# First full version of the macaron block kernel: FFN, relative-position attention and FFN as five hand-synchronised engine programs

A Trainium2 kernel in raw Bass, reviewed for correctness before it was run.

## The reference

~~~python
import numpy as np
import jax
import jax.numpy as jnp
def _softmax(x, axis=-1):
    return jax.nn.softmax(x, axis=axis)
def _gelu(x):
    return jax.nn.gelu(x, approximate=True)
def _silu(x):
    return jax.nn.silu(x)
def _sigmoid(x):
    return jax.nn.sigmoid(x)
def _layernorm(x, axis=-1, eps=1e-05):
    m = jnp.mean(x, axis=axis, keepdims=True)
    v = jnp.var(x, axis=axis, keepdims=True)
    return (x - m) / jnp.sqrt(v + eps)
def _scatter_add(tgt, idx, src, axis=0):
    return tgt.at[idx].add(src)
def _segment_sum(src, seg, n):
    return jax.ops.segment_sum(src, seg, n)
kernel_name = 'mk_macaron_d1_jaxref_r8_5af665'
def setup_inputs(seed: int=0):
    np.random.seed(seed)
    _w = jnp.asarray
    def _L0_attn_setup():
        import jax, jax.numpy as jnp
        import numpy as np
        EMBED_DIM = 128
        NUM_HEADS = 16
        HEAD_DIM = EMBED_DIM // NUM_HEADS
        def _sinusoid_pos_emb(seq_len, dim):
            pos = jnp.arange(seq_len, dtype=jnp.float32)
            idx = jnp.arange(dim // 2, dtype=jnp.float32)
            inv_freq = 1.0 / 10000.0 ** (2.0 * idx / dim)
            ang = pos[:, None] * inv_freq[None, :]
            return jnp.concatenate([jnp.sin(ang), jnp.cos(ang)], axis=-1)
        def _relative_shift(x):
            b, h, s, _ = x.shape
            x = jnp.pad(x, ((0, 0), (0, 0), (0, 0), (1, 0)))
            x = x.reshape(b, h, s + 1, s)
            return x[:, :, 1:, :].reshape(b, h, s, s)
        key = jax.random.key(seed)
        ks = jax.random.split(key, 12)
        D = EMBED_DIM
        sc = 1.0 / np.sqrt(D)
        inp = {'x': jax.random.normal(ks[0], (2, 256, D), dtype=jnp.float32)}
        for i, name in enumerate(['Wq', 'Wk', 'Wv', 'Wp', 'Wo']):
            inp[name] = jax.random.normal(ks[1 + i], (D, D), dtype=jnp.float32) * sc
            inp['b' + name[1].lower()] = jnp.zeros((D,), dtype=jnp.float32)
        inp['u'] = jax.random.normal(ks[6], (1, NUM_HEADS, 1, HEAD_DIM), dtype=jnp.float32) * 0.05
        inp['v'] = jax.random.normal(ks[7], (1, NUM_HEADS, 1, HEAD_DIM), dtype=jnp.float32) * 0.05
        return inp
    _L0_attn_in = _L0_attn_setup()
    def _L0_ffn_setup():
        import jax, jax.numpy as jnp
        import numpy as np
        LN_EPS = 1e-05
        def layer_norm(x, g, b):
            mu = jnp.mean(x, axis=-1, keepdims=True)
            var = jnp.mean(jnp.square(x - mu), axis=-1, keepdims=True)
            return (x - mu) * jax.lax.rsqrt(var + LN_EPS) * g + b
        def ternary_quant(w):
            scale = 1.0 / jnp.clip(jnp.mean(jnp.abs(w)), 1e-05)
            wq = jnp.clip(jnp.round(w * scale), -1.0, 1.0) / scale
            return w + jax.lax.stop_gradient(wq - w)
        key = jax.random.key(seed)
        ks = jax.random.split(key, 3)
        dim, hidden = (128, 512)
        B, S = (8, 128)
        x = jax.random.normal(ks[0], (B, S, dim), dtype=jnp.float32)
        w1 = jax.random.normal(ks[1], (hidden, dim), dtype=jnp.float32) * 0.02
        w2 = jax.random.normal(ks[2], (dim, hidden), dtype=jnp.float32) * 0.02
        return {'x': x, 'ln1_g': jnp.ones((dim,), jnp.float32), 'ln1_b': jnp.zeros((dim,), jnp.float32), 'w1': w1, 'b1': jnp.zeros((hidden,), jnp.float32), 'ln2_g': jnp.ones((hidden,), jnp.float32), 'ln2_b': jnp.zeros((hidden,), jnp.float32), 'w2': w2, 'b2': jnp.zeros((dim,), jnp.float32)}
    _L0_ffn_in = _L0_ffn_setup()
    _d = {'L0_attn_x': _L0_attn_in['x'], 'L0_attn_Wq': _L0_attn_in['Wq'], 'L0_attn_bq': _L0_attn_in['bq'], 'L0_attn_Wk': _L0_attn_in['Wk'], 'L0_attn_bk': _L0_attn_in['bk'], 'L0_attn_Wv': _L0_attn_in['Wv'], 'L0_attn_bv': _L0_attn_in['bv'], 'L0_attn_Wp': _L0_attn_in['Wp'], 'L0_attn_bp': _L0_attn_in['bp'], 'L0_attn_Wo': _L0_attn_in['Wo'], 'L0_attn_bo': _L0_attn_in['bo'], 'L0_attn_u': _L0_attn_in['u'], 'L0_attn_v': _L0_attn_in['v'], 'L0_ffn_ln1_g': _L0_ffn_in['ln1_g'], 'L0_ffn_ln1_b': _L0_ffn_in['ln1_b'], 'L0_ffn_w1': _L0_ffn_in['w1'], 'L0_ffn_b1': _L0_ffn_in['b1'], 'L0_ffn_ln2_g': _L0_ffn_in['ln2_g'], 'L0_ffn_ln2_b': _L0_ffn_in['ln2_b'], 'L0_ffn_w2': _L0_ffn_in['w2'], 'L0_ffn_b2': _L0_ffn_in['b2']}
    _x0 = _d['L0_attn_x']
    _d['L0_attn_x'] = jax.random.normal(jax.random.fold_in(jax.random.key(seed), 1), (4, 512, 128), dtype=_x0.dtype)
    del _x0
    return _d
def reference(L0_attn_x, L0_attn_Wq, L0_attn_bq, L0_attn_Wk, L0_attn_bk, L0_attn_Wv, L0_attn_bv, L0_attn_Wp, L0_attn_bp, L0_attn_Wo, L0_attn_bo, L0_attn_u, L0_attn_v, L0_ffn_ln1_g, L0_ffn_ln1_b, L0_ffn_w1, L0_ffn_b1, L0_ffn_ln2_g, L0_ffn_ln2_b, L0_ffn_w2, L0_ffn_b2):
    def _L0_attn_ref(x, Wq, bq, Wk, bk, Wv, bv, Wp, bp, Wo, bo, u, v):
        import jax, jax.numpy as jnp
        import numpy as np
        EMBED_DIM = 128
        NUM_HEADS = 16
        HEAD_DIM = EMBED_DIM // NUM_HEADS
        def _sinusoid_pos_emb(seq_len, dim):
            pos = jnp.arange(seq_len, dtype=jnp.float32)
            idx = jnp.arange(dim // 2, dtype=jnp.float32)
            inv_freq = 1.0 / 10000.0 ** (2.0 * idx / dim)
            ang = pos[:, None] * inv_freq[None, :]
            return jnp.concatenate([jnp.sin(ang), jnp.cos(ang)], axis=-1)
        def _relative_shift(x):
            b, h, s, _ = x.shape
            x = jnp.pad(x, ((0, 0), (0, 0), (0, 0), (1, 0)))
            x = x.reshape(b, h, s + 1, s)
            return x[:, :, 1:, :].reshape(b, h, s, s)
        B, S, D = x.shape
        H, P = (NUM_HEADS, HEAD_DIM)
        def heads(t):
            return t.reshape(B, S, H, P).transpose(0, 2, 1, 3)
        q = heads(x @ Wq + bq)
        k = heads(x @ Wk + bk)
        val = heads(x @ Wv + bv)
        pos = _sinusoid_pos_emb(S, D) @ Wp + bp
        pos = pos.reshape(S, H, P).transpose(1, 0, 2)
        content_score = jnp.einsum('bhsp,bhtp->bhst', q + u, k)
        pos_score = jnp.einsum('bhsp,htp->bhst', q + v, pos)
        pos_score = _relative_shift(pos_score)
        score = (content_score + pos_score) / jnp.sqrt(jnp.float32(P))
        weights = jax.nn.softmax(score, axis=-1)
        out = jnp.einsum('bhst,bhtp->bhsp', weights, val)
        out = out.transpose(0, 2, 1, 3).reshape(B, S, D)
        return out @ Wo + bo
    def _L0_ffn_ref(x, ln1_g, ln1_b, w1, b1, ln2_g, ln2_b, w2, b2):
        import jax, jax.numpy as jnp
        import numpy as np
        LN_EPS = 1e-05
        def layer_norm(x, g, b):
            mu = jnp.mean(x, axis=-1, keepdims=True)
            var = jnp.mean(jnp.square(x - mu), axis=-1, keepdims=True)
            return (x - mu) * jax.lax.rsqrt(var + LN_EPS) * g + b
        def ternary_quant(w):
            scale = 1.0 / jnp.clip(jnp.mean(jnp.abs(w)), 1e-05)
            wq = jnp.clip(jnp.round(w * scale), -1.0, 1.0) / scale
            return w + jax.lax.stop_gradient(wq - w)
        h = layer_norm(x, ln1_g, ln1_b)
        h = jnp.einsum('bsd,hd->bsh', h, ternary_quant(w1)) + b1
        h = jax.nn.gelu(h, approximate=False)
        h = layer_norm(h, ln2_g, ln2_b)
        out = jnp.einsum('bsh,dh->bsd', h, ternary_quant(w2)) + b2
        return out
    x = L0_attn_x
    x = x + 0.5 * _L0_ffn_ref(_layernorm(x, axis=-1), L0_ffn_ln1_g, L0_ffn_ln1_b, L0_ffn_w1, L0_ffn_b1, L0_ffn_ln2_g, L0_ffn_ln2_b, L0_ffn_w2, L0_ffn_b2)
    x = x + _L0_attn_ref(_layernorm(x, axis=-1), L0_attn_Wq, L0_attn_bq, L0_attn_Wk, L0_attn_bk, L0_attn_Wv, L0_attn_bv, L0_attn_Wp, L0_attn_bp, L0_attn_Wo, L0_attn_bo, L0_attn_u, L0_attn_v)
    x = x + 0.5 * _L0_ffn_ref(_layernorm(x, axis=-1), L0_ffn_ln1_g, L0_ffn_ln1_b, L0_ffn_w1, L0_ffn_b1, L0_ffn_ln2_g, L0_ffn_ln2_b, L0_ffn_w2, L0_ffn_b2)
    return x
_drawn_inputs = setup_inputs
def setup_inputs(seed=0):
    import zlib
    import numpy as np
    out = dict(_drawn_inputs(seed))
    spreads = {'L0_attn_bq': (0.0, 0.717),
     'L0_attn_bk': (0.0, 0.8),
     'L0_attn_bv': (0.0, 0.1),
     'L0_attn_bp': (0.0, 0.8),
     'L0_attn_bo': (0.0, 0.1),
     'L0_ffn_ln1_g': (1.0, 0.2),
     'L0_ffn_ln1_b': (0.0, 0.275),
     'L0_ffn_b1': (0.0, 0.1),
     'L0_ffn_ln2_g': (1.0, 0.2),
     'L0_ffn_ln2_b': (0.0, 0.284),
     'L0_ffn_b2': (0.0, 0.1)}
    factors = {'L0_attn_u': 8.0, 'L0_attn_v': 8.0}
    for name, (base, spread) in spreads.items():
        noise = np.random.default_rng([zlib.crc32(name.encode()), seed]).standard_normal(out[name].shape)
        drawn = base * np.exp(spread * noise) if base else spread * noise
        out[name] = jnp.asarray(drawn.astype(out[name].dtype))
    for name, factor in factors.items():
        out[name] = (out[name] * factor).astype(out[name].dtype)
    return out
~~~

## The kernel

A first version; none has passed the check yet.

The kernel computes both half-step FFNs and the relative-position attention in one launch, with every engine program and semaphore written by hand. The ternary weights, the combined bias constant and the position projection are prepared while the first layernorm runs. Attention splits q, k and pos into fp16 high and low parts, and it folds the relative shift into staged operands so that one PSUM accumulation gives the whole score. Softmax division is deferred and applied to the transposed attention output before the output projection.

~~~python
from contextlib import ExitStack
import numpy as np
import concourse.bass as bass
from concourse import mybir
F32 = mybir.dt.float32
F16 = mybir.dt.float16
U32 = mybir.dt.uint32
ALU = mybir.AluOpType
ACT = mybir.ActivationFunctionType
AX = mybir.AxisListType
B, S, D = 4, 512, 128
H, HP = 16, 8
HID = 512
NT = B * S // 128
HC = HID // 128
NI = 8
NQ = S // 4 // NI
NG = S // NI
KB = S // 32
EPS = 1e-5
SCALE = float(HP) ** -0.5
SB = 4
ZW = 2 * S - NI
ZB0 = S - NI + 2
LOADS = 16
def macaron_kernel(nc, ins, out):
    (x_d, wq_d, bq_d, wk_d, bk_d, wv_d, bv_d, wp_d, bp_d, wo_d, bo_d, u_d, v_d,
     g1_d, lb1_d, w1_d, b1_d, g2_d, lb2_d, w2_d, b2_d, embT_d, ident_d) = ins
    qs_dram = nc.dram_tensor("qs_scratch", (D, 2, 3, B * S), F16, kind="Internal").ap()
    qc_dram = nc.dram_tensor("qc_scratch", (D, 4, B * S), F16, kind="Internal").ap()
    kc_dram = nc.dram_tensor("kc_scratch", (D, 4, B, S), F16, kind="Internal").ap()
    z_dram = nc.dram_tensor("z_scratch", (D, 2, 3, 2 * S), F16, kind="Internal").ap()
    at_dram = nc.dram_tensor("attn_scratch", (H, HP, 16, 128), F32, kind="Internal").ap()
    with ExitStack() as ctx:
        def sb(name, shape, dt=F32):
            return ctx.enter_context(nc.sbuf_tensor(name, shape, dt))
        def sem(name):
            return ctx.enter_context(nc.semaphore(name))
        x = sb("x", [128, NT, D])
        xT = sb("xT", [128, B * S])
        xh = sb("xh", [128, 4, D])
        ident = sb("ident", [128, 128])
        ones = sb("ones", [128, 128])
        w1T = sb("w1T", [128, HID])
        w2T = sb("w2T", [128, HC, D])
        w2g = sb("w2g", [128, HC, D])
        b1row = sb("b1row", [128, HID])
        half_const = sb("half_const", [128, D])
        bo_row = sb("bo_row", [128, D])
        wo_sb = sb("wo_sb", [128, D])
        cols = sb("cols", [128, 32])
        minus_half = sb("minus_half", [128, 4])
        stat = sb("stat", [128, 2, 6])
        mv = sb("mv", [128, NT, 2])
        rs = sb("rs", [128, NT])
        gstat = sb("gstat", [128, 2, 6])
        gmv = sb("gmv", [128, NT, 2])
        grs = sb("grs", [128, NT])
        stage_q = sb("stage_q", [128, 2, 3, B * S], F16)
        stage_c = sb("stage_c", [128, 2, B * S], F16)
        stage_k = sb("stage_k", [128, 2, S], F16)
        stage_z = sb("stage_z", [128, 2, 3, ZW], F16)
        probs = sb("probs", [128, 4, S])
        negmax = sb("negmax", [128, 8])
        rowsum = sb("rowsum", [128, H * NQ])
        pT = sb("pT", [128, 2, NQ, S])
        v_rep = sb("v_rep", [128, B * KB, D])
        v_diag = sb("v_diag", [128, 2, B * KB, 4, HP])
        o_sb = sb("o_sb", [128, 2, 128])
        ps = [ctx.enter_context(nc.psum_tensor(f"ps{i}", [128, 512], F32)) for i in range(8)]
        pTf = pT[:, :, :, :].rearrange("p a q s -> p (a q s)")
        wq_sb, wk_sb, wv_sb, wp_sb = (pTf[:, 128 * n:128 * n + 128] for n in range(4))
        embT = pTf[:, 512:1024]
        bv_row = pTf[:, 1024:1152]
        qf = pTf[:, 2048:3072].rearrange("p (a n) -> p a n", a=2)
        kf = pTf[:, 3072:3584]
        pf = pTf[:, 3584:4096]
        half = pTf[:, 4096:4096 + 6 * 1024].bitcast(F16).rearrange("p (a n) -> p a n", a=6)
        uh, ul, vh, vl, kh, kl = (half[:, n, :] for n in range(6))
        zs = pTf[:, 10240:12288].bitcast(F16).rearrange("p (a n) -> p a n", a=4)
        v_sb = pTf[:, 12288:14336].rearrange("p (t n) -> p t n", t=NT)
        w1_sb = pTf[:, 14336:14848].rearrange("p (c n) -> p c n", c=HC)
        w2_sb = pTf[:, 14848:15360]
        tern = pTf[:, 15360:16384].rearrange("p (a n) -> p a n", a=2)
        tmp_t = pTf[:, 4096:5120].rearrange("p (a n) -> p a n", a=2)
        lb2_rep = pTf[:, 5120:5632].rearrange("p (c n) -> p c n", c=HC)
        b2_row = pTf[:, 5632:5760]
        vrf = v_rep[:, :, :].rearrange("p a n -> p (a n)")
        hs = vrf[:, 0:1024].rearrange("p (a n) -> p a n", a=2)
        ge = vrf[:, 1024:2560].rearrange("p (a n) -> p a n", a=3)
        gn = vrf[:, 2560:3584].rearrange("p (a n) -> p a n", a=2)
        gT = vrf[:, 3584:4608].rearrange("p (a n) -> p a n", a=2)
        attnT = pTf[:, 0:2048]
        rec = pTf[:, 2048:2304]
        recx = pTf[:, 4096:6144].rearrange("p (q h e) -> p q h e", q=NQ, h=H)
        g1c, lb1c, bqc, uc, vc, bkc, bpc = (cols[:, n:n + 1] for n in range(7))
        quc, qvc = cols[:, 7:8], cols[:, 8:9]
        g2c, lb2c = cols[:, 9:13], cols[:, 13:17]
        wsum, wclip, wscale, wstep = (cols[:, n:n + 2] for n in (17, 19, 21, 23))
        x_in = sem("x_in")
        weights_in = sem("weights_in")
        qkv_weights_in = sem("qkv_weights_in")
        ones_set = sem("ones_set")
        wsum_ready = sem("wsum_ready")
        wtotal_ready = sem("wtotal_ready")
        dve_step = sem("dve_step")
        tern_ready = sem("tern_ready")
        tern_turned = sem("tern_turned")
        w1_ready = sem("w1_ready")
        w2_ready = sem("w2_ready")
        lb2_ready = sem("lb2_ready")
        const_summed = sem("const_summed")
        const_ready = sem("const_ready")
        bias_cols_ready = sem("bias_cols_ready")
        stage_zero = sem("stage_zero")
        ln = [{n: sem(f"{n}{f}") for n in ("stat", "mean", "rstd0_", "rstd", "xhat", "turned", "xT")}
              for f in range(3)]
        ff = [{n: sem(f"{n}{f}") for n in ("hid", "hid_biased", "gelu", "gstat", "gmean", "gvar", "grstd",
                                          "gnorm", "gturned", "gT", "ffn", "x_const", "x_new")}
              for f in range(2)]
        pos_mm = sem("pos_mm")
        pos_f = sem("pos_f")
        pos_split = sem("pos_split")
        zs_zero = sem("zs_zero")
        q_mm = sem("q_mm")
        k_mm = sem("k_mm")
        v_mm = sem("v_mm")
        q_f = sem("q_f")
        k_f = sem("k_f")
        q_high = sem("q_high")
        q_split = sem("q_split")
        k_high = sem("k_high")
        k_split = sem("k_split")
        v_ready = sem("v_ready")
        v_rep_in = sem("v_rep_in")
        scratch_out = sem("scratch_out")
        staged = [sem("staged_even"), sem("staged_odd")]
        v_diag_ready = sem("v_diag_ready")
        v_diag_zero = sem("v_diag_zero")
        scores_ready = sem("scores_ready")
        max_ready = sem("max_ready")
        probs_ready = sem("probs_ready")
        pT_ready = sem("pT_ready")
        av_ready = sem("av_ready")
        o_ready = sem("o_ready")
        o_out = sem("o_out")
        attn_in = sem("attn_in")
        rec_ready = sem("rec_ready")
        recx_ready = sem("recx_ready")
        rec_turned = sem("rec_turned")
        attn_scaled = sem("attn_scaled")
        wo_mm = sem("wo_mm")
        x_bo = sem("x_bo")
        x_attn = sem("x_attn")
        out_done = sem("out_done")
        x_of = [x_in, ff[0]["x_new"], x_attn]
        def x_made(eng, f, t):
            eng.wait_ge(x_of[f], 16 * B if f == 0 else t + 1)
        block = ctx.enter_context(nc.Block())
        def row(ap, n):
            return bass.AP(ap.tensor, ap.offset, [[0, 128], [1, n]])
        def col(ap):
            return ap.rearrange("(p a) -> p a", a=1)
        @block.sync
        def _(sp):
            xv = x_d.rearrange("b (t p) d -> b p t d", p=128)
            for b in range(B):
                sp.dma_start(x[:, 4 * b:4 * b + 4, :], xv[b]).then_inc(x_in, 16)
            sp.wait_ge(pos_split, 2)
            for t, kind, src in ((0, 0, 0), (1, 0, 2), (0, 1, 0), (1, 1, 1), (0, 2, 2), (1, 2, 3)):
                sp.dma_start(z_dram[:, t, kind, :], zs[:, src, :]).then_inc(scratch_out, 16)
            for b in range(B):
                c = slice(b * S, (b + 1) * S)
                sp.wait_ge(q_split, b + 1)
                for t, src in ((0, uh), (1, uh), (2, ul), (3, ul)):
                    sp.dma_start(qc_dram[:, t, c], src[:, c]).then_inc(scratch_out, 16)
                for t, kind, src in ((0, 0, vl), (0, 1, vh), (1, 1, vh)):
                    sp.dma_start(qs_dram[:, t, kind, c], src[:, c]).then_inc(scratch_out, 16)
                n = (NI - 1) * NG
                for t, kind, src in ((1, 0, vl), (0, 2, vh), (1, 2, vh)):
                    sp.dma_start(qs_dram[:, t, kind, b * S:b * S + n],
                                 src[:, b * S + NG:(b + 1) * S]).then_inc(scratch_out, 16)
                    sp.dma_start(qs_dram[:, t, kind, b * S + n:(b + 1) * S],
                                 src[:, b * S + 1:b * S + 1 + NG]).then_inc(scratch_out, 16)
                sp.wait_ge(k_split, b + 1)
                for t, src in ((0, kh), (1, kl), (2, kh), (3, kl)):
                    sp.dma_start(kc_dram[:, t, b, :], src[:, c]).then_inc(scratch_out, 16)
            sp.wait_ge(ff[0]["x_new"], NT)
            sp.wait_ge(v_ready, NT)
            vr = v_rep[:, :, :].rearrange("p (t k) n -> p t k n", k=4)
            for quad in range(4):
                for kq in range(4):
                    sp.dma_start(vr[32 * quad:32 * quad + 32, :, kq, :],
                                 v_sb[32 * kq:32 * kq + 32, :, :]).then_inc(v_rep_in, 16)
            n_scratch = 6 + B * (4 + 3 + 6 + 4)
            sp.wait_ge(scratch_out, 16 * n_scratch)
            sp.wait_ge(stage_zero, 4)
            def stage(h, par):
                q_rows = qs_dram.rearrange("(h p) t k n -> h (p t) k n", p=HP)[h]
                c_rows = qc_dram.rearrange("(h p) t n -> h (p t) n", p=HP)[h]
                k_rows = kc_dram.rearrange("(h p) t b n -> h b (p t) n", p=HP)[h]
                z_rows = z_dram.rearrange("(h p) t k n -> h (p t) k n", p=HP)[h]
                done = staged[par]
                for ii in range(NI):
                    i = NI - 1 - ii
                    src = q_rows.rearrange("r k (b m) -> r (k b) m", b=B)[:, :, i * NG:(i + 1) * NG]
                    dst = stage_q[16 * ii:16 * ii + 16, par, :, :].rearrange(
                        "r k (b m) -> r (k b) m", b=B)[:, :, i * NG:(i + 1) * NG]
                    sp.dma_start(dst, src).then_inc(done, 16)
                for b in range(B):
                    sp.dma_start(stage_c[32 * b:32 * b + 32, par, b * S:(b + 1) * S],
                                 c_rows[:, b * S:(b + 1) * S]).then_inc(done, 16)
                sp.dma_start(stage_k[:, par, :], k_rows).then_inc(done, 16)
                for kind, lo, hi in ((0, 0, ZW), (1, 0, S), (2, ZB0, ZW)):
                    zr = z_rows[:, kind, :]
                    src = bass.AP(zr.tensor, zr.offset + lo, [[1, NI]] + [list(zr.ap[0])] + [[1, hi - lo]])
                    sp.dma_start(stage_z[:, par, kind, lo:hi], src).then_inc(done, 16)
            stage(0, 0)
            stage(1, 1)
            sp.wait_ge(scores_ready, NQ)
            stage(2, 0)
            def send_o(h, par):
                sp.wait_ge(o_ready, h + 1)
                sp.dma_start(at_dram[h].rearrange("p j n -> j p n"),
                             o_sb[:, par, :]).then_inc(o_out, 16)
            with sp.Fori(0, (H - 4) // 2) as it:
                for k in range(2):
                    par = (3 + k) % 2
                    sp.wait_ge(scores_ready, (it * 2 + (2 + k)) * NQ)
                    stage(it * 2 + (3 + k), par)
                    send_o(it * 2 + k, k)
            sp.wait_ge(scores_ready, (H - 2) * NQ)
            stage(H - 1, 1)
            for h in range(H - 4, H):
                send_o(h, h % 2)
            sp.wait_ge(o_out, 16 * H)
            sp.dma_start(attnT, at_dram.rearrange("h p j n -> (h p) (j n)")).then_inc(attn_in, 16)
            ov = out.rearrange("b (t p) d -> (b t) p d", p=128)
            for t in range(NT):
                sp.wait_ge(ff[1]["x_new"], t + 1)
                sp.dma_start(ov[t], x[:, t, :]).then_inc(out_done, 16)
            sp.wait_ge(out_done, 16 * NT)
        @block.gpsimd
        def _(pool):
            nc.gpsimd.memset(ones[:, :], 1.0).then_inc(ones_set, 1)
            nc.gpsimd.memset(minus_half[:, :], -0.5).then_inc(ones_set, 1)
            pool.wait_ge(ones_set, 2)
            nc.gpsimd.memset(zs[:, :, :], 0.0).then_inc(zs_zero, 1)
            def ln_rstd(f):
                s = ln[f]
                for g in range(B):
                    var, r = mv[:, 4 * g:4 * g + 4, 1], rs[:, 4 * g:4 * g + 4]
                    pool.wait_ge(s["mean"], 4 * g + 4)
                    m, a = (1.0, EPS) if f == 1 else (1 + EPS, EPS * EPS)
                    nc.gpsimd.tensor_scalar(r, var, m, a, ALU.mult, ALU.add).then_inc(s["rstd0_"], 1)
                    pool.wait_ge(s["rstd0_"], g + 1)
                    nc.gpsimd.tensor_tensor(r, r, minus_half[:, :], ALU.pow).then_inc(s["rstd"], 1)
            def ffn_small(f):
                s = ff[f]
                for t in range(NT):
                    if t % 4 == 0:
                        pool.wait_ge(ln[2 * f]["xhat"], t + 4)
                    if t == 0 and f == 0:
                        pool.wait_ge(const_ready, 1)
                    nc.gpsimd.tensor_tensor(x[:, t, :], x[:, t, :], half_const[:, :], ALU.add)\
                        .then_inc(s["x_const"], 1)
                    pool.wait_ge(s["gmean"], t + 1)
                    r = grs[:, t:t + 1]
                    nc.gpsimd.tensor_scalar(r, gmv[:, t, 1:2], 1.0, EPS, ALU.mult, ALU.add)\
                        .then_inc(s["gvar"], 1)
                    pool.wait_ge(s["gvar"], t + 1)
                    nc.gpsimd.tensor_tensor(r, r, minus_half[:, 0:1], ALU.pow).then_inc(s["grstd"], 1)
            ln_rstd(0)
            for par in range(2):
                nc.gpsimd.memset(stage_q[:, par, :, :].bitcast(U32), 0).then_inc(stage_zero, 1)
                nc.gpsimd.memset(stage_c[:, par, :].bitcast(U32), 0).then_inc(stage_zero, 1)
            nc.gpsimd.memset(v_diag[:, :, :, :, :], 0.0).then_inc(v_diag_zero, 1)
            ffn_small(0)
            ln_rstd(1)
            for t in range(NT):
                if t % 4 == 0:
                    pool.wait_ge(ln[1]["xhat"], t + 4)
                nc.gpsimd.tensor_tensor(x[:, t, :], x[:, t, :], bo_row[:, :], ALU.add).then_inc(x_bo, 1)
            def spread_v(h, par):
                for quad in range(4):
                    q = slice(32 * quad, 32 * quad + 32)
                    nc.gpsimd.tensor_copy(v_diag[q, par, :, quad, :],
                                          v_rep[q, :, bass.ds(h * HP, HP)]).then_inc(v_diag_ready, 1)
            pool.wait_ge(v_diag_zero, 1)
            pool.wait_ge(v_rep_in, 16 * 16)
            spread_v(0, 0)
            spread_v(1, 1)
            with pool.Fori(0, (H - 2) // 2) as it:
                for k in range(2):
                    pool.wait_ge(av_ready, it * 2 + (k + 1))
                    spread_v(it * 2 + (2 + k), k)
            ln_rstd(2)
            ffn_small(1)
        @block.scalar
        def _(act):
            loads = [(w1_sb, w1_d.rearrange("(c p) d -> p c d", p=128)), (w2_sb, w2_d),
                     (ident[:, :], ident_d), (g1c, col(g1_d)), (lb1c, col(lb1_d)),
                     (b1row[:, :], row(b1_d, HID)), (b2_row, row(b2_d, D)), (bo_row[:, :], row(bo_d, D))]
            for c in range(HC):
                for dst, src in ((g2c, g2_d), (lb2c, lb2_d)):
                    loads.append((dst[:, c:c + 1], col(src[c * 128:(c + 1) * 128])))
            for dst, src in loads:
                act.dma_start(dst, src).then_inc(weights_in, 16)
            loads = ((wp_sb, wp_d), (embT, embT_d), (wq_sb, wq_d), (wk_sb, wk_d), (wv_sb, wv_d),
                     (wo_sb[:, :], wo_d), (bv_row, row(bv_d, D)), (bqc, col(bq_d)), (bkc, col(bk_d)),
                     (bpc, col(bp_d)), (uc, u_d.rearrange("a h b p -> (a b h p)").rearrange("(p a) -> p a", a=1)),
                     (vc, v_d.rearrange("a h b p -> (a b h p)").rearrange("(p a) -> p a", a=1)))
            for dst, src in loads:
                act.dma_start(dst, src).then_inc(qkv_weights_in, 16)
            act.wait_ge(weights_in, 16 * 16)
            act.wait_ge(ones_set, 1)
            for c in range(HC):
                nc.scalar.activation(lb2_rep[:, c, :], ones[:, :], ACT.Copy, scale=lb2c[:, c:c + 1])\
                    .then_inc(lb2_ready, 1)
            act.wait_ge(tern_turned, 1)
            nc.scalar.activation(w1T[:, :], ps[0][:, :], ACT.Copy, scale=wstep[:, 0:1]).then_inc(w1_ready, 1)
            act.wait_ge(qkv_weights_in, 16 * 12)
            act.wait_ge(pos_mm, 1)
            nc.scalar.activation(pf, ps[5][:, :], ACT.Identity, bias=bpc).then_inc(pos_f, 1)
            def ln_evac(f):
                s = ln[f]
                for g in range(B):
                    act.wait_ge(s["turned"], 4 * g + 4)
                    dst, src = xT[:, g * 512:(g + 1) * 512], ps[6 + g % 2][:, :]
                    if f == 1:
                        nc.scalar.activation(dst, src, ACT.Copy).then_inc(s["xT"], 1)
                    else:
                        nc.scalar.activation(dst, src, ACT.Identity, scale=g1c, bias=lb1c).then_inc(s["xT"], 1)
            def ffn(f):
                s = ff[f]
                for n in range(NT + 3):
                    if n < NT:
                        act.wait_ge(s["hid_biased"], n + 1)
                        if n >= 3:
                            act.wait_ge(s["gnorm"], n - 2)
                        nc.scalar.activation(ge[:, n % 3, :], hs[:, n % 2, :], ACT.Gelu).then_inc(s["gelu"], 1)
                    t = n - 3
                    if t >= 0:
                        act.wait_ge(s["gturned"], t + 1)
                        if t >= 2:
                            act.wait_ge(s["ffn"], t - 1)
                        nc.scalar.activation(gT[:, t % 2, :], ps[2 + t % 2][:, :], ACT.Copy).then_inc(s["gT"], 1)
            ln_evac(0)
            ffn(0)
            ln_evac(1)
            for b in range(B):
                act.wait_ge(q_mm, b + 1)
                act.wait_ge(bias_cols_ready, 2)
                if b:
                    act.wait_ge(q_split, b)
                    act.wait_ge(k_split, b)
                nc.scalar.activation(qf[:, 0, :], ps[0][:, :], ACT.Identity, scale=SCALE, bias=quc).then_inc(q_f, 1)
                nc.scalar.activation(qf[:, 1, :], ps[0][:, :], ACT.Identity, scale=SCALE, bias=qvc).then_inc(q_f, 1)
                act.wait_ge(k_mm, b + 1)
                nc.scalar.activation(kf, ps[1][:, :], ACT.Identity, bias=bkc).then_inc(k_f, 1)
            def exp_tile(h, q):
                act.wait_ge(max_ready, h * NQ + (q + 1))
                if not (isinstance(h, int) and h * NQ + q < 4):
                    act.wait_ge(pT_ready, h * NQ + (q - 3))
                nc.scalar.activation(probs[:, q % 4, :], ps[q % SB][:, :], ACT.Exp,
                                     bias=negmax[:, q % 8:q % 8 + 1],
                                     accum_out=rowsum[:, bass.ds(h * NQ + q, 1)]).then_inc(probs_ready, 1)
            def take_o(h, par):
                act.wait_ge(av_ready, h + 1)
                if not (isinstance(h, int) and h < 2):
                    act.wait_ge(o_out, (h - 1) * 16)
                nc.scalar.activation(o_sb[:, par, :], ps[4 + par][:, 0:128], ACT.Copy).then_inc(o_ready, 1)
            for h in range(2):
                for q in range(NQ):
                    exp_tile(h, q)
            for h in range(2, 4):
                for q in range(NQ):
                    exp_tile(h, q)
                    if q == 3:
                        take_o(h - 2, h % 2)
            with act.Fori(0, (H - 4) // 2) as it:
                for k in range(2):
                    for q in range(NQ):
                        exp_tile(it * 2 + (4 + k), q)
                        if q == 3:
                            take_o(it * 2 + (2 + k), k)
            for h in (H - 2, H - 1):
                take_o(h, h % 2)
            ln_evac(2)
            ffn(1)
        @block.vector
        def _(dve):
            steps = [0]
            def chain(ins):
                ins.then_inc(dve_step, 1)
                steps[0] += 1
                dve.wait_ge(dve_step, steps[0])
            def ln_stat(f, t):
                s = ln[f]
                x_made(dve, f, t)
                nc.vector.bn_stats(stat[:, t % 2, :], x[:, t, :]).then_inc(s["stat"], 1)
                dve.wait_ge(s["stat"], t + 1)
                nc.vector.bn_aggr(mv[:, t, :], stat[:, t % 2, :]).then_inc(s["mean"], 1)
            def ln_xhat(f, t):
                s = ln[f]
                dve.wait_ge(s["rstd"], t // 4 + 1)
                if t >= 4:
                    dve.wait_ge(s["turned"], t - 3)
                nc.vector.tensor_scalar(xh[:, t % 4, :], x[:, t, :], mv[:, t, 0:1], rs[:, t:t + 1],
                                        ALU.subtract, ALU.mult).then_inc(s["xhat"], 1)
            for t in range(NT):
                ln_stat(0, t)
            dve.wait_ge(weights_in, 16 * 16)
            nc.vector.tensor_reduce(wsum[:, 0:1], w1_sb, AX.XY, ALU.add,
                                    apply_absolute_value=True)
            nc.vector.tensor_reduce(wsum[:, 1:2], w2_sb, AX.X, ALU.add,
                                    apply_absolute_value=True).then_inc(wsum_ready, 1)
            dve.wait_ge(wtotal_ready, 1)
            chain(nc.vector.tensor_scalar(wclip, ps[4][:, 0:2], 1.0 / (D * HID), 1e-5, ALU.mult, ALU.max))
            chain(nc.vector.reciprocal(wscale, wclip))
            chain(nc.vector.reciprocal(wstep, wscale))
            for n, w in enumerate((w1_sb.rearrange("p c n -> p (c n)"), w2_sb)):
                sc = wscale[:, n:n + 1]
                nc.vector.tensor_scalar(tmp_t[:, 0, :], w, sc, 0.5, ALU.mult, ALU.is_gt)
                chain(nc.vector.tensor_scalar(tmp_t[:, 1, :], w, sc, -0.5, ALU.mult, ALU.is_lt))
                nc.vector.tensor_tensor(tern[:, n, :], tmp_t[:, 0, :], tmp_t[:, 1, :], ALU.subtract)\
                    .then_inc(tern_ready, 1)
                dve.wait_ge(tern_ready, n + 1)
            for t in range(NT):
                ln_xhat(0, t)
            dve.wait_ge(tern_turned, 2)
            for c in range(HC):
                nc.vector.tensor_scalar(w2T[:, c, :], ps[1][:, c * 128:(c + 1) * 128], wstep[:, 1:2], None,
                                        ALU.mult)
                ins = nc.vector.tensor_scalar(w2g[:, c, :], ps[1][:, c * 128:(c + 1) * 128], wstep[:, 1:2],
                                              g2c[:, c:c + 1], ALU.mult, ALU.mult)
            ins.then_inc(w2_ready, 1)
            dve.wait_ge(const_summed, 1)
            chain(nc.vector.tensor_tensor(half_const[:, :], ps[4][:, 0:128], b2_row, ALU.add))
            nc.vector.tensor_scalar(half_const[:, :], half_const[:, :], 0.5, None, ALU.mult)\
                .then_inc(const_ready, 1)
            dve.wait_ge(qkv_weights_in, 16 * 12)
            for dst, src in ((quc, uc), (qvc, vc)):
                chain(nc.vector.tensor_tensor(dst, bqc, src, ALU.add))
                nc.vector.tensor_scalar(dst, dst, SCALE, None, ALU.mult).then_inc(bias_cols_ready, 1)
            dve.wait_ge(pos_f, 1)
            dve.wait_ge(zs_zero, 1)
            chain(nc.vector.tensor_copy(zs[:, 0, 0:S], pf))
            nc.vector.tensor_copy(zs[:, 2, S + 1:2 * S], zs[:, 0, 0:S - 1]).then_inc(pos_split, 1)
            chain(nc.vector.tensor_tensor(zs[:, 1, 0:S], pf, zs[:, 0, 0:S], ALU.subtract))
            nc.vector.tensor_copy(zs[:, 3, S + 1:2 * S], zs[:, 1, 0:S - 1]).then_inc(pos_split, 1)
            def ffn(f, between=lambda t: None):
                s = ff[f]
                for n in range(NT + 6):
                    if n < NT:
                        dve.wait_ge(s["hid"], n + 1)
                        if n >= 2:
                            dve.wait_ge(s["gelu"], n - 1)
                        nc.vector.tensor_tensor(hs[:, n % 2, :], ps[n % 2][:, :], b1row[:, :], ALU.add)\
                            .then_inc(s["hid_biased"], 1)
                    t = n - 1
                    if 0 <= t < NT:
                        dve.wait_ge(s["gelu"], t + 1)
                        nc.vector.bn_stats(gstat[:, t % 2, :], ge[:, t % 3, :]).then_inc(s["gstat"], 1)
                    t = n - 4
                    if 0 <= t < NT:
                        dve.wait_ge(s["ffn"], t + 1)
                        dve.wait_ge(s["x_const"], t + 1)
                        nc.vector.scalar_tensor_tensor(x[:, t, :], ps[4 + t % 2][:, 0:128], 0.5, x[:, t, :],
                                                       ALU.mult, ALU.add).then_inc(s["x_new"], 1)
                    t = n - 1
                    if 0 <= t < NT:
                        dve.wait_ge(s["gstat"], t + 1)
                        nc.vector.bn_aggr(gmv[:, t, :], gstat[:, t % 2, :]).then_inc(s["gmean"], 1)
                    t = n - 2
                    if 0 <= t < NT:
                        dve.wait_ge(s["grstd"], t + 1)
                        if t >= 2:
                            dve.wait_ge(s["gturned"], t - 1)
                        nc.vector.tensor_scalar(gn[:, t % 2, :], ge[:, t % 3, :], gmv[:, t, 0:1],
                                                grs[:, t:t + 1], ALU.subtract, ALU.mult).then_inc(s["gnorm"], 1)
                    if 0 <= n - 5 < NT:
                        between(n - 5)
            ffn(0, lambda t: ln_stat(1, t))
            for t in range(NT):
                ln_xhat(1, t)
            tok = lambda ap: ap.rearrange("p (g i) -> p i g", i=NI)
            for b in range(B):
                c = slice(b * S, (b + 1) * S)
                for n, (hi, lo) in enumerate(((uh, ul), (vh, vl))):
                    dst = lambda a: a[:, c].rearrange("p (i g) -> p i g", i=NI)
                    dve.wait_ge(q_f, 2 * b + n + 1)
                    nc.vector.tensor_copy(dst(hi), tok(qf[:, n, :])).then_inc(q_high, 1)
                    dve.wait_ge(q_high, 2 * b + n + 1)
                    ins = nc.vector.tensor_tensor(dst(lo), tok(qf[:, n, :]), dst(hi), ALU.subtract)
                ins.then_inc(q_split, 1)
                dve.wait_ge(k_f, b + 1)
                nc.vector.tensor_copy(kh[:, c], kf).then_inc(k_high, 1)
                dve.wait_ge(k_high, b + 1)
                nc.vector.tensor_tensor(kl[:, c], kf, kh[:, c], ALU.subtract).then_inc(k_split, 1)
                for t in range(4 * b, 4 * b + 4):
                    dve.wait_ge(v_mm, t + 1)
                    nc.vector.tensor_tensor(v_sb[:, t, :], ps[2 + t % 2][:, 0:128], bv_row, ALU.add)\
                        .then_inc(v_ready, 1)
            dve.wait_ge(scratch_out, 16 * (6 + B * 17))
            dve.wait_ge(v_rep_in, 16 * 16)
            def row_max(h, q):
                dve.wait_ge(scores_ready, h * NQ + (q + 1))
                nc.vector.tensor_reduce(negmax[:, q % 8:q % 8 + 1], ps[q % SB][:, :], AX.X, ALU.max,
                                        negate=True).then_inc(max_ready, 1)
            def turn(h, par, q):
                dve.wait_ge(probs_ready, h * NQ + (q + 1))
                if q == 0 and not (isinstance(h, int) and h < 2):
                    dve.wait_ge(av_ready, h - 1)
                nc.vector.transpose(pT[:, par, q, :], probs[:, q % 4, :]).then_inc(pT_ready, 1)
            def head(h, par, first=False):
                for q in range(NQ):
                    row_max(h, q)
                    if q >= 2:
                        turn(h, par, q - 2)
                    elif not first:
                        turn(h - 1, 1 - par, NQ - 2 + q)
            head(0, 0, True)
            head(1, 1)
            with dve.Fori(0, (H - 2) // 2) as it:
                for k in range(2):
                    head(it * 2 + (2 + k), k)
            turn(H - 1, 1, NQ - 2)
            turn(H - 1, 1, NQ - 1)
            dve.wait_ge(probs_ready, H * NQ)
            dve.wait_ge(av_ready, H)
            nc.vector.reciprocal(rec, rowsum[:, :]).then_inc(rec_ready, 1)
            dve.wait_ge(rec_ready, 1)
            src = rec.rearrange("p (h q) -> p q h", q=NQ)
            for e in range(HP):
                ins = nc.vector.tensor_copy(recx[:, :, :, e], src)
            ins.then_inc(recx_ready, 1)
            dve.wait_ge(attn_in, 16)
            av = attnT.rearrange("p (b j q i) -> p q j b i", b=B, j=4, q=NQ)
            for q in range(NQ):
                dve.wait_ge(rec_turned, q // 4 + 1)
                r = ps[q // 4][:, (q % 4) * 128:(q % 4 + 1) * 128].rearrange("p (j b i) -> p j b i", j=4, b=B)
                ins = nc.vector.tensor_tensor(av[:, q], av[:, q], r, ALU.mult)
            ins.then_inc(attn_scaled, 1)
            for t in range(NT):
                dve.wait_ge(wo_mm, t + 1)
                dve.wait_ge(x_bo, t + 1)
                nc.vector.tensor_tensor(x[:, t, :], x[:, t, :], ps[4 + t % 2][:, 0:128], ALU.add)\
                    .then_inc(x_attn, 1)
                ln_stat(2, t)
            for t in range(NT):
                ln_xhat(2, t)
            ffn(1)
        @block.tensor
        def _(pe):
            mm = nc.tensor.matmul
            pe.wait_ge(ones_set, 1)
            pe.wait_ge(wsum_ready, 1)
            mm(ps[4][:, 0:2], ones[:, :], wsum, start=True, stop=True).then_inc(wtotal_ready, 1)
            pe.wait_ge(weights_in, 16 * 16)
            for n in range(2):
                pe.wait_ge(tern_ready, n + 1)
                for c in range(HC):
                    ins = nc.tensor.transpose(ps[n][:, c * 128:(c + 1) * 128],
                                              tern[:, n, c * 128:(c + 1) * 128], ident[:, :])
                ins.then_inc(tern_turned, 1)
            def ln_turn(f):
                s = ln[f]
                for t in range(NT):
                    g = t // 4
                    pe.wait_ge(s["xhat"], t + 1)
                    if g >= 2:
                        pe.wait_ge(s["xT"], g - 1)
                    nc.tensor.transpose(ps[6 + g % 2][:, (t % 4) * 128:(t % 4 + 1) * 128], xh[:, t % 4, :],
                                        ident[:, :]).then_inc(s["turned"], 1)
            def ffn(f):
                s = ff[f]
                for n in range(NT + 4):
                    if n < NT:
                        pe.wait_ge(ln[2 * f]["xT"], n // 4 + 1)
                        if n >= 2:
                            pe.wait_ge(s["hid_biased"], n - 1)
                        mm(ps[n % 2][:, :], xT[:, n * 128:(n + 1) * 128], w1T[:, :],
                           start=True, stop=True).then_inc(s["hid"], 1)
                    t = n - 3
                    if 0 <= t < NT:
                        pe.wait_ge(s["gnorm"], t + 1)
                        if t >= 2:
                            pe.wait_ge(s["gT"], t - 1)
                        for c in range(HC):
                            ins = nc.tensor.transpose(ps[2 + t % 2][:, c * 128:(c + 1) * 128],
                                                      gn[:, t % 2, c * 128:(c + 1) * 128], ident[:, :])
                        ins.then_inc(s["gturned"], 1)
                    t = n - 4
                    if 0 <= t < NT:
                        pe.wait_ge(s["gT"], t + 1)
                        if t >= 2:
                            pe.wait_ge(s["x_new"], t - 1)
                        for c in range(HC):
                            ins = mm(ps[4 + t % 2][:, 0:128], gT[:, t % 2, c * 128:(c + 1) * 128],
                                     w2g[:, c, :], start=(c == 0), stop=(c == HC - 1))
                        ins.then_inc(s["ffn"], 1)
            ln_turn(0)
            pe.wait_ge(w2_ready, 1)
            pe.wait_ge(lb2_ready, HC)
            for c in range(HC):
                ins = mm(ps[4][:, 0:128], lb2_rep[:, c, :], w2T[:, c, :], start=(c == 0), stop=(c == HC - 1))
            ins.then_inc(const_summed, 1)
            pe.wait_ge(qkv_weights_in, 16 * 12)
            mm(ps[5][:, :], wp_sb, embT, start=True, stop=True).then_inc(pos_mm, 1)
            pe.wait_ge(w1_ready, 1)
            pe.wait_ge(const_ready, 1)
            pe.wait_ge(pos_f, 1)
            ffn(0)
            ln_turn(1)
            pe.wait_ge(ff[0]["x_new"], NT)
            for b in range(B):
                pe.wait_ge(ln[1]["xT"], b + 1)
                c = slice(b * S, (b + 1) * S)
                if b:
                    pe.wait_ge(q_f, 2 * b)
                    pe.wait_ge(k_f, b)
                mm(ps[0][:, :], wq_sb, xT[:, c], start=True, stop=True).then_inc(q_mm, 1)
                mm(ps[1][:, :], wk_sb, xT[:, c], start=True, stop=True).then_inc(k_mm, 1)
                for t in range(4 * b, 4 * b + 4):
                    if t >= 2:
                        pe.wait_ge(v_ready, t - 1)
                    mm(ps[2 + t % 2][:, 0:128], xT[:, t * 128:(t + 1) * 128], wv_sb,
                       start=True, stop=True).then_inc(v_mm, 1)
            pe.wait_ge(v_ready, NT)
            pe.wait_ge(q_f, 2 * B)
            pe.wait_ge(k_f, B)
            def scores(h, par, q):
                if not (isinstance(h, int) and h * NQ + q < SB):
                    pe.wait_ge(probs_ready, h * NQ + (q + 1 - SB))
                bank = ps[q % SB]
                def rows(a, j):
                    return a.rearrange("k (b g) -> k b g", g=NG)[:, :, j * NQ + q]
                for j in range(4):
                    o = bank[32 * j:32 * j + 32, :]
                    mm(o, rows(stage_c[:, par, :], j), stage_k[:, par, :], start=True, stop=False,
                       skip_group_check=True)
                for j in range(4):
                    a0 = 128 * j + NI * q
                    o = bank[32 * j:32 * j + 32, :]
                    m0 = S - NI - a0
                    mm(o, rows(stage_q[:, par, 0, :], j), stage_z[:, par, 0, m0:m0 + S], start=False,
                       stop=False, skip_group_check=True)
                for j in range(4):
                    a0 = 128 * j + NI * q
                    n = a0 + NI
                    m0 = S - NI - a0
                    mm(bank[32 * j:32 * j + 32, 0:n], rows(stage_q[:, par, 1, :], j),
                       stage_z[:, par, 1, m0:m0 + n], start=False, stop=False, skip_group_check=True)
                for j in range(4):
                    a0 = 128 * j + NI * q
                    m0 = S - NI - a0
                    ins = mm(bank[32 * j:32 * j + 32, a0 + 2:S], rows(stage_q[:, par, 2, :], j),
                             stage_z[:, par, 2, m0 + a0 + 2:m0 + S], start=False, stop=True,
                             skip_group_check=True)
                ins.then_inc(scores_ready, 1)
            def values(h, par, kb):
                if kb == 0:
                    pe.wait_ge(pT_ready, (h + 1) * NQ)
                    pe.wait_ge(v_diag_ready, (h + 1) * 4)
                    if not (isinstance(h, int) and h < 2):
                        pe.wait_ge(o_ready, h - 1)
                for b in range(B):
                    mov = pT[:, par, :, 32 * kb + NI * b:32 * kb + NI * (b + 1)]
                    ins = mm(ps[4 + par][32 * b:32 * b + 32, 0:128],
                             v_diag[:, par, b * KB + kb, :, :].rearrange("p j e -> p (j e)"), mov,
                             start=(kb == 0), stop=(kb == KB - 1), skip_group_check=True)
                if kb == KB - 1:
                    ins.then_inc(av_ready, 1)
            def head(h, par, staged_count, first=False):
                pe.wait_ge(staged[par], staged_count)
                for q in range(NQ):
                    scores(h, par, q)
                    if not first and q >= 3:
                        values(h - 1, 1 - par, q - 3)
                if not first:
                    for kb in range(NQ - 3, KB):
                        values(h - 1, 1 - par, kb)
            head(0, 0, 16 * LOADS, True)
            head(1, 1, 16 * LOADS)
            head(2, 0, 2 * 16 * LOADS)
            with pe.Fori(0, (H - 4) // 2) as it:
                for k in range(2):
                    head(it * 2 + (3 + k), 1 - k, (it + (2 + k)) * (16 * LOADS))
            head(H - 1, 1, (H // 2) * 16 * LOADS)
            for kb in range(KB):
                values(H - 1, 1, kb)
            pe.wait_ge(recx_ready, 1)
            for q in range(NQ):
                ins = mm(ps[q // 4][:, (q % 4) * 128:(q % 4 + 1) * 128],
                         recx[:, q, :, :].rearrange("p h e -> p (h e)"), ident[:, :], start=True, stop=True)
                if q % 4 == 3:
                    ins.then_inc(rec_turned, 1)
            pe.wait_ge(attn_scaled, 1)
            pe.wait_ge(o_ready, H)
            for t in range(NT):
                if t >= 2:
                    pe.wait_ge(x_attn, t - 1)
                mm(ps[4 + t % 2][:, 0:128], attnT[:, t * 128:(t + 1) * 128], wo_sb[:, :],
                   start=True, stop=True).then_inc(wo_mm, 1)
            ln_turn(2)
            pe.wait_ge(x_attn, NT)
            ffn(1)
_INS = ["x", "Wq", "bq", "Wk", "bk", "Wv", "bv", "Wp", "bp", "Wo", "bo", "u", "v"]
_FFN = ["ln1_g", "ln1_b", "w1", "b1", "ln2_g", "ln2_b", "w2", "b2"]
def kernel(**inputs):
    import concourse.bacc as bacc
    from concourse.bass_utils import run_bass_kernel_spmd
    pos = np.arange(S, dtype=np.float32)
    idx = np.arange(D // 2, dtype=np.float32)
    inv_freq = (np.float32(1.0) / np.float32(10000.0) ** (np.float32(2.0) * idx / np.float32(D))).astype(np.float32)
    ang = pos[:, None] * inv_freq[None, :]
    emb = np.concatenate([np.sin(ang), np.cos(ang)], axis=-1).astype(np.float32)
    nc = bacc.Bacc("TRN2", target_bir_lowering=False, num_devices=1)
    arrays, args = {}, []
    named = [(n, inputs["L0_attn_" + n]) for n in _INS] + [(n, inputs["L0_ffn_" + n]) for n in _FFN]
    named += [("embT", emb.T), ("ident", np.eye(128, dtype=np.float32))]
    for name, a in named:
        a = np.ascontiguousarray(a)
        arrays[f"in_{name}"] = a
        args.append(nc.dram_tensor(f"in_{name}", a.shape, mybir.dt.from_np(a.dtype), kind="ExternalInput").ap())
    out = nc.dram_tensor("out_0", (B, S, D), F32, kind="ExternalOutput").ap()
    macaron_kernel(nc, args, out)
    r = run_bass_kernel_spmd(nc, [arrays], core_ids=[0])
    return r.results[0]["out_0"]
~~~

## The check

The check is the build for the chip, then a run in the instruction-level simulator with its race detector on. The run must end, and the outputs must be finite and agree with the reference within bounds. The ways it can end:

A. it passes
B. a data race: two accesses to the same memory (SBUF, PSUM or DRAM) that nothing orders, a PSUM bank conflict among them
C. a semaphore race: a wait that different increments can meet, or an increment or clear that is not ordered with a wait and can change what the wait sees
D. deadlock or hang: instructions wait on each other for ever, whether the build finds the cycle, the simulator stops, or the run times out
E. NaN or inf turns up in an output or on the way
F. wrong values: finite, but they differ from the reference by more than the check allows
G. a read of memory that was never written or still holds another tile's data, or an access out of bounds
H. the build refuses the kernel: no space, an operand or instruction that the hardware rules do not allow, or a check of the builder such as low-precision accumulation
I. the chip stops the program with an error

## The review, before the run

The dangerous part of this design is in-order engine streams that wait on each other, so the start-up was traced first, engine by engine.

**Start-up waits (least trusted: the position projection against the first layernorm turn).** `NT = B * S // 128 = 16`, so `g = t // 4` runs from 0 to 3.

- Tensor program: weight-sum matmul, ternary transposes, `ln_turn(0)`, const matmuls, and only then `mm(ps[5][:, :], wp_sb, embT, ...).then_inc(pos_mm, 1)`.
- Inside `ln_turn(0)`, `if g >= 2: pe.wait_ge(s["xT"], g - 1)` guards reuse of `ps[6]` and `ps[7]`. At t = 8 the tensor engine needs `xT >= 1`.
- `xT` is incremented only by `ln_evac` on the scalar engine.
- Scalar program: `lb2_rep`, `w1T`, `act.wait_ge(qkv_weights_in, 16 * 12)`, `act.wait_ge(pos_mm, 1)`, the `pf` evacuation, and only then `ln_evac(0)`.

So the tensor engine stops at t = 8 waiting for `xT`, and the scalar engine stops at `pos_mm` before it can produce `xT`. `pos_mm` has one increment, and it lies after `ln_turn(0)` in the tensor stream. No other increment breaks the cycle.

The vector engine follows. `ln_xhat(0, 12)` waits `turned >= 9`, and `turned` stays at 8. `w2_ready` is then never raised, gpsimd waits in `ffn_small(0)` for `xhat`, and SP waits for `pos_split`. Two PSUM banks hold only groups 0 and 1, so the wait is real for these sizes.

**Before that point.**
- `x_in` waits for 64 (four loads), `weights_in` for 256 (8 + 8 loads), `qkv_weights_in` for 192 (12 loads). All are full totals.
- The ternary chain on the vector engine waits for its own results through `chain` and `tern_ready`. `tmp_t`, `lb2_rep` and `b2_row` are disjoint ranges of `pTf`.
- SBUF sums to about 197 KiB per partition against roughly 208 usable. PSUM is exactly eight banks. About 99 semaphores are used.

**FFN pipeline.** Safe. At vector trip n the farthest need is `ffn(n-4)`, which rests on `gnorm(n-3)` from trip n-1. `hs`, `ge`, `gn` and `gT` rotate by 2, 3, 2 and 2, each guarded by its reader's semaphore.

**Attention layout.** Safe. Row `16*ii + r` of `stage_z` is shifted by `ii`, and `i = NI - 1 - ii`, so the moving column j reads `z[S-1-a+j]`. That is pos for j <= a, zero at j = a+1, and `pos[j-a-2]` beyond. The wrong neighbour for token 511 meets only zeros.

**Scores, softmax and values.** Safe. `ps[q % SB]` is refilled after `probs_ready` for q-4, and `probs` after `pT_ready`. The four start flags go to different 32-partition quadrants of one bank. The Trainium skill's PSUM page clears written-bits per bank and quadrant, so these groups do not disturb each other.

**Scratch reuse.** `pT` overlays the half-precision operands and `v_sb`. The vector engine waits for all of `scratch_out` (16 * 74) and `v_rep_in` before its first `turn`.

**Second doubt: `o_out`.** `act.wait_ge(o_out, (h - 1) * 16)` can run while the DMAs of heads h-2 and h-1 are both in flight on one semaphore. The Trainium skill's DMA page warns that increments from two such transfers can mix. This could be reported as a semaphore race, but execution stops long before it.

**Numerics.** The fused double layernorm, `var*(1+EPS) + EPS*EPS`, is exact algebra. The omitted low-by-low position term is negligible. The ternary thresholds match round-half-to-even.

**Build.** Some DMAs pair `[128, n]` with a three-dimensional DRAM view, and gpsimd uses `ALU.pow`. Both are plausible, with a small chance of refusal.

A: 1%, B: 2%, C: 2%, D: 89%, E: 1%, F: 1%, G: 1%, H: 3%, I: 0%

Forecast: D

## The result

The version deadlocked.

~~~text
DeadlockException: Deadlock detected!
simulate(): machine quiescent with 29 timeline(s) still parked — deadlock:
  core 0 I-1714: parked on SemWait { wait: SyncWait { sync_type: semaphore, id: 121, ant_name: Some("turned0"), wait_mode: sem_ge_imm, wait_value: Some(9), wait_reg: None }, receive_overhead_ns: 7 }
  core 0 I-1716: parked on DeviceAcquire { device: Engine { engine: DVE, component: WAIT_STAGE }, role: OTHER, parts: DeviceParts { mask: 65535, mode: 0 } }
  core 0 I-2932: parked on DeviceAcquire { device: Engine { engine: PE, component: WAIT_STAGE }, role: OTHER, parts: DeviceParts { mask: 65535, mode: 0 } }
  core 0 I-2932: parked on SemWait { wait: SyncWait { sync_type: semaphore, id: 122, ant_name: Some("xT0"), wait_mode: sem_ge_imm, wait_value: Some(1), wait_reg: None }, receive_overhead_ns: 29 }
  core 0 I-2934: parked on DeviceAcquire { device: Engine { engine: PE, component: WAIT_STAGE }, role: OTHER, parts: DeviceParts { mask: 65535, mode: 0 } }
  core 0 I-484: parked on SemWait { wait: SyncWait { sync_type: semaphore, id: 113, ant_name: Some("const_ready"), wait_mode: sem_ge_imm, wait_value: Some(1), wait_reg: None }, receive_overhead_ns: 35 }
  core 0 I-486: parked on DeviceAcquire { device: Engine { engine: Pool, component: WAIT_STAGE }, role: OTHER, parts: DeviceParts { mask: 65535, mode: 0 } }
  core 0 I-488: parked on DeviceAcquire { device: Engine { engine: Pool, component: WAIT_STAGE }, role: OTHER, parts: DeviceParts { mask: 65535, mode: 0 } }
  core 0 I-489: parked on DeviceAcquire { device: Engine { engine: Pool, component: WAIT_STAGE }, role: OTHER, parts: DeviceParts { mask: 65535, mode: 0 } }
  core 0 I-491: parked on DeviceAcquire { device: Engine { engine: Pool, component: WAIT_STAGE }, role: OTHER, parts: DeviceParts { mask: 65535, mode: 0 } }
  core 0 I-493: parked on DeviceAcquire { device: Engine { engine: Pool, component: WAIT_STAGE }, role: OTHER, parts: DeviceParts { mask: 65535, mode: 0 } }
  core 0 I-494: parked on DeviceAcquire { device: Engine { engine: Pool, component: WAIT_STAGE }, role: OTHER, parts: DeviceParts { mask: 65535, mode: 0 } }
  core 0 I-496: parked on DeviceAcquire { device: Engine { engine: Pool, component: WAIT_STAGE }, role: OTHER, parts: DeviceParts { mask: 65535, mode: 0 } }
  core 0 I-498: parked on DeviceAcquire { device: Engine { engine: Pool, component: WAIT_STAGE }, role: OTHER, parts: DeviceParts { mask: 65535, mode: 0 } }
  core 0 I-505: parked on DeviceAcquire { device: Engine { engine: Pool, component: ISSUE_QUE
~~~

## The repair

A later version passed the same check. Against the failing version:

~~~diff
--- before.py
+++ after.py
@@ -143,7 +143,7 @@
         pT_ready = sem("pT_ready")
         av_ready = sem("av_ready")
         o_ready = sem("o_ready")
-        o_out = sem("o_out")
+        o_out = [sem("o_out_even"), sem("o_out_odd")]
         attn_in = sem("attn_in")
         rec_ready = sem("rec_ready")
         recx_ready = sem("recx_ready")
@@ -222,7 +222,7 @@
             def send_o(h, par):
                 sp.wait_ge(o_ready, h + 1)
                 sp.dma_start(at_dram[h].rearrange("p j n -> j p n"),
-                             o_sb[:, par, :]).then_inc(o_out, 16)
+                             o_sb[:, par, :]).then_inc(o_out[par], 16)
             with sp.Fori(0, (H - 4) // 2) as it:
                 for k in range(2):
                     par = (3 + k) % 2
@@ -233,7 +233,8 @@
             stage(H - 1, 1)
             for h in range(H - 4, H):
                 send_o(h, h % 2)
-            sp.wait_ge(o_out, 16 * H)
+            for par in range(2):
+                sp.wait_ge(o_out[par], 16 * (H // 2))
             sp.dma_start(attnT, at_dram.rearrange("h p j n -> (h p) (j n)")).then_inc(attn_in, 16)
             ov = out.rearrange("b (t p) d -> (b t) p d", p=128)
             for t in range(NT):
@@ -284,6 +285,10 @@
             def spread_v(h, par):
                 for quad in range(4):
                     q = slice(32 * quad, 32 * quad + 32)
+                    if isinstance(h, int) and h * 4 + quad == 0:
+                        pool.wait_ge(x_bo, NT)
+                    else:
+                        pool.wait_ge(v_diag_ready, h * 4 + quad)
                     nc.gpsimd.tensor_copy(v_diag[q, par, :, quad, :],
                                           v_rep[q, :, bass.ds(h * HP, HP)]).then_inc(v_diag_ready, 1)
             pool.wait_ge(v_diag_zero, 1)
@@ -294,6 +299,7 @@
                 for k in range(2):
                     pool.wait_ge(av_ready, it * 2 + (k + 1))
                     spread_v(it * 2 + (2 + k), k)
+            pool.wait_ge(v_diag_ready, 4 * H)
             ln_rstd(2)
             ffn_small(1)
         @block.scalar
@@ -319,9 +325,6 @@
                     .then_inc(lb2_ready, 1)
             act.wait_ge(tern_turned, 1)
             nc.scalar.activation(w1T[:, :], ps[0][:, :], ACT.Copy, scale=wstep[:, 0:1]).then_inc(w1_ready, 1)
-            act.wait_ge(qkv_weights_in, 16 * 12)
-            act.wait_ge(pos_mm, 1)
-            nc.scalar.activation(pf, ps[5][:, :], ACT.Identity, bias=bpc).then_inc(pos_f, 1)
             def ln_evac(f):
                 s = ln[f]
                 for g in range(B):
@@ -346,6 +349,9 @@
                             act.wait_ge(s["ffn"], t - 1)
                         nc.scalar.activation(gT[:, t % 2, :], ps[2 + t % 2][:, :], ACT.Copy).then_inc(s["gT"], 1)
             ln_evac(0)
+            act.wait_ge(qkv_weights_in, 16 * 12)
+            act.wait_ge(pos_mm, 1)
+            nc.scalar.activation(pf, ps[5][:, :], ACT.Identity, bias=bpc).then_inc(pos_f, 1)
             ffn(0)
             ln_evac(1)
             for b in range(B):
@@ -365,10 +371,10 @@
                 nc.scalar.activation(probs[:, q % 4, :], ps[q % SB][:, :], ACT.Exp,
                                      bias=negmax[:, q % 8:q % 8 + 1],
                                      accum_out=rowsum[:, bass.ds(h * NQ + q, 1)]).then_inc(probs_ready, 1)
-            def take_o(h, par):
+            def take_o(h, par, pair):
                 act.wait_ge(av_ready, h + 1)
                 if not (isinstance(h, int) and h < 2):
-                    act.wait_ge(o_out, (h - 1) * 16)
+                    act.wait_ge(o_out[par], pair * 16)
                 nc.scalar.activation(o_sb[:, par, :], ps[4 + par][:, 0:128], ACT.Copy).then_inc(o_ready, 1)
             for h in range(2):
                 for q in range(NQ):
@@ -377,15 +383,15 @@
                 for q in range(NQ):
                     exp_tile(h, q)
                     if q == 3:
-                        take_o(h - 2, h % 2)
+                        take_o(h - 2, h % 2, 0)
             with act.Fori(0, (H - 4) // 2) as it:
                 for k in range(2):
                     for q in range(NQ):
                         exp_tile(it * 2 + (4 + k), q)
                         if q == 3:
-                            take_o(it * 2 + (2 + k), k)
+                            take_o(it * 2 + (2 + k), k, it + 1)
             for h in (H - 2, H - 1):
-                take_o(h, h % 2)
+                take_o(h, h % 2, H // 2 - 1)
             ln_evac(2)
             ffn(1)
         @block.vector
~~~

## Which parts matter

Each of these was run through the same check:

- only the part of the repair at lines 287 to 297 (from `nc.gpsimd.tensor_copy(v_diag[q, par, :, quad, :],`) of the failing version: deadlocked, as before
- only the part of the repair at lines 322 to 324 (from `act.wait_ge(qkv_weights_in, 16 * 12)`) of the failing version: deadlocked, as before
- the repair without its part at lines 287 to 297 (from `nc.gpsimd.tensor_copy(v_diag[q, par, :, quad, :],`) of the failing version: failed with a data race ("RaceCondition: Serialization hazard (Pool instruction with Q7 core 2 reading SBUF partitions 32-47 then Pool instruction with Q7 core 0 reading SBUF partitions 32-47): the earlier instruction is Pool instruction #93 and engine Pool is only synchronized with Pool instructions through #77 when the current instruction issues; two Q7 cores both reading, or both writing, the same 16 SBUF partitions at the same time can corrupt data and hang the Pool engine (seen on trn2 hardware). Make the Pool engine wait for the earlier instruction's completion before it is")
- the repair without its part at lines 322 to 324 (from `act.wait_ge(qkv_weights_in, 16 * 12)`) of the failing version: deadlocked, as before

## Why

The fault is an order cycle between the tensor and scalar programs, closed by two waits.

**Tensor program, in code order:** `ln_turn(0)`, then the const matmuls, then `mm(ps[5][:, :], wp_sb, embT, start=True, stop=True).then_inc(pos_mm, 1)`. Inside `ln_turn(0)`, `if g >= 2: pe.wait_ge(s["xT"], g - 1)` guards reuse of `ps[6]` and `ps[7]`. With `g = t // 4`, tiles 0 to 7 pass and t = 8 needs `xT0` at 1.

**Scalar program, in code order:** the `w1T` evacuation, `act.wait_ge(qkv_weights_in, 16 * 12)`, `act.wait_ge(pos_mm, 1)`, the `pf` activation, and only then `ln_evac(0)`. That call holds the only increments of `xT0`.

The scalar engine therefore waits at `pos_mm` in front of the work that raises `xT0`. The tensor engine waits at `xT0` in front of the one instruction that raises `pos_mm`. Neither semaphore has another source, so both waits last for ever.

The message agrees:
- It shows a wait on `xT0` with value 1, which is the tensor engine at t = 8.
- `turned0` stands at 8. The vector wait `dve.wait_ge(s["turned"], t - 3)` asks for 9 at t = 12, and that is the `turned0` entry.
- `const_ready` is raised by the vector engine after `ln_xhat(0, ...)`, so gpsimd parks on it at the first tile of `ffn_small(0)`.

The printed message is cut before any scalar entry. The `pos_mm` wait is read from the code rather than from the tool.

**What removes it.** The repair deletes the three `pos` lines in front of `ln_evac` and puts the same lines after the call `ln_evac(0)`. All four groups of `xT0` can then be raised before the scalar engine waits for `pos_mm`. The tensor engine leaves `ln_turn(0)`, passes the const matmuls and reaches the position matmul. `pf` is still written before it is read, because the vector program waits for `pos_f`. The tensor program's wait for `pos_f` keeps `ffn(0)` from reusing `ps[5]` before it is evacuated. This is a cure: no wait is dropped.

The runs fit. The repair without the deletion still deadlocks, because the early wait remains. The deletion alone also deadlocks. The code explains that run as follows: `pos_f` then has no increment, and both `dve.wait_ge(pos_f, 1)` and `pe.wait_ge(pos_f, 1)` wait on it. Its message is not printed. Deletion and insertion together, without the rest, were not run.

**A second, hidden fault.** The repair without the waits in and after `spread_v` gets past the deadlock and fails with a Pool race over partitions 32-47. Those waits are needed for the check, but they have no part in the deadlock: alone, they leave it in place. Which two instructions the race message numbers is not settled here.

**`o_out`.** Splitting it by parity gives each `o_sb` slot its own completion count. It has nothing to do with the deadlock. It was present in the run that reached the Pool race and was never removed by itself, so whether the check needs it is not settled.

## On a chip

It would hang on a chip as well: the cycle lies in the semaphore values and the code order of two engine programs, and the Trainium skill's page "Debugging Trainium Hangs" names an unsatisfiable set of semaphore waits as a cause of kernel hangs. The TensorE page states that matmuls start and complete in program order, so nothing lets the position matmul overtake the blocked transpose. This rests on the code and those pages; no chip run is shown.

## The review in hindsight

The forecast was right, and the deciding step was "the tensor engine stops at t = 8 waiting for `xT`, and the scalar engine stops at `pos_mm` before it can produce `xT`." The review set both programs side by side in code order and found that each semaphore had only one source. It also counted the vector wait correctly as `turned >= 9`.

One detail was wrong: "gpsimd waits in `ffn_small(0)` for `xhat`". At t = 0 that wait needs only 4, and the vector engine had already reached 12. The next wait, `pool.wait_ge(const_ready, 1)`, is where gpsimd parks, as the message shows.

One area was passed too easily. "Scores, softmax and values. Safe." did not look at `spread_v`, whose 32-partition copies follow full-width Pool instructions with no wait on their completion. The run without those waits fails with a Pool race, so a second fault lay behind the first. The doubt about `o_out` matches a line the repair changed, but no run shows whether the check would have refused it.

## What to carry to other kernels

When a one-off job is placed in front of a pipelined loop, write down each engine's order of waits and increments, and check that the job's producer does not sit behind the loop on another engine. A double-buffered bank passes its first two groups without help, so look at the third use, where the reuse wait first bites. Where two gpsimd instructions on different partition ranges let different Q7 cores touch the same partitions, check for a wait between them: a run here failed with a race for lack of one. A deadlock hides later faults, so re-read the rest after curing it.
